# A change to a kernel

A Trainium2 kernel in raw Bass. Each change is traced through the code before it is run; then its result is given, and at the end why.

## The kernel

This version passes the check below. Parts that the changes do not touch are left out, as marked.

~~~python
import math
from contextlib import ExitStack
import concourse.bass as bass
from concourse import mybir
ALU = mybir.AluOpType
ACT = mybir.ActivationFunctionType
AX = mybir.AxisListType
F32 = mybir.dt.float32
F32R = mybir.dt.float32r
I32 = mybir.dt.int32
U8 = mybir.dt.uint8
P = 128
BANK = 512
Q32 = 32
HI, LO = 0, 1
PASSES = ((HI, HI), (HI, LO), (LO, HI))
# ... lines 17 to 19 left out
):
    NB, T, D = x.shape
    S = ctx_in.shape[1]
    HD = q_weight.shape[2]
    H = q_weight.shape[1]
    HID = w_gate.shape[0]
    DC = D // P
    G = H * HD // P
    HG = P // HD
    TOK = NB * T
    NT = TOK // P
# ... lines 31 to 33 left out
    NJ = HID // P
# ... lines 35 to 40 left out
    WK = HID * D // (NB // 2) // P
    W_EXACT = 256
    assert (T, HD, D, S, NB) == (Q32, Q32, BANK, SF + 1, Q32) and RL <= 288
    RLP = 288
    rel_dram = nc.dram_tensor("rel_scratch", (H, RLP), F32, kind="Internal").ap()
    with ExitStack() as keep:
        def sb(name, shape, dt=F32, stack=keep):
            return stack.enter_context(nc.sbuf_tensor(name, shape, dt))
        def sem(name):
            return keep.enter_context(nc.semaphore(name))
        bank = [keep.enter_context(nc.psum_tensor(f"bank{i}", [P, BANK], F32)) for i in range(8)]
        ident = sb("ident", [P, P])
        blockmask = sb("blockmask", [P, P])
        eye32 = sb("eye32", [P, Q32])
        halfneg = sb("halfneg", [P, P])
        xres = sb("xres", [P, NT, D])
# ... lines 57 to 72 left out
        ob_bc = sb("ob_bc", [P, D])
        ph1 = ExitStack()
        wkT = sb("wkT", [P, 2, DC, D], F32R, ph1)
        wvT = sb("wvT", [P, 2, DC, D], F32R, ph1)
        ctxn = sb("ctxn", [P, 2, DC, D], F32, ph1)
        V = sb("V", [P, 2, 4, D], F32, ph1)
# ... lines 79 to 98 left out
        wk_nat = Pn[:].rearrange("p a g s -> p (a g s)")[:, 0:DC * D].rearrange("p (c n) -> p c n", c=DC)
        wv_nat = PT[:].rearrange("p a c s -> p (a c s)")[:, 0:DC * D].rearrange("p (c n) -> p c n", c=DC)
        wq_nat = biasmask[:].rearrange("p a g s -> p (a g s)")[:, 0:DC * D].rearrange("p (c n) -> p c n", c=DC)
        wqT = V[:, 1]
        maskf_rel = maskf[:].rearrange("p b s -> p (b s)")[0:H, 0:RLP]
# ... lines 104 to 108 left out
        ph1.close()
        ph2 = ExitStack()
        vw = sb("vw", [P, DC, D], F32, ph2)
        ow_nat = sb("ow_nat", [P, DC, D], F32, ph2)
        owT = sb("owT", [P, DC, D], F32, ph2)
        w2 = sb("w2", [P, G, D], F32, ph2)
        wo_nat = sb("wo_nat", [P, DC, D], F32, ph2)
        qw = sb("qw", [P, DC, D], F32, ph2)
        woT = sb("woT", [P, DC, D], F32, ph2)
        xh_first = sb("xh_first", [P, 4, D], F32, ph2)
        sb("over_oT", [P, G, TOK], F32, ph2)
        q2T = sb("q2T", [P, G, TOK], F32, ph2)
# ... lines 121 to 128 stand in the diff
        lg2 = sb("lg2", [P, H, Q32], F32, ph2)
        e2 = sb("e2", [P, H, Q32], F32, ph2)
        p2 = sb("p2", [P, H, Q32], F32, ph2)
        p2T = sb("p2T", [P, H, Q32], F32, ph2)
        m2 = sb("m2", [P, H], F32, ph2)
        s2 = sb("s2", [P, H], F32, ph2)
# ... lines 135 to 140 stand in the diff
        oT2 = oT[:].rearrange("p g t b -> p g (t b)")
        xn2T = oT2
        xh = (xh_first, wo_nat)
        ph3 = ExitStack()
        wT = sb("wT", [P, 2, 3, 2, D], F32R, ph3)
        sb("over_w2", [P, G, D], F32, ph3)
        xn3T = sb("xn3T", [P, 2, DC, TOK], F32R, ph3)
        xh3 = sb("xh3", [P, NT, D], F32, ph3)
# ... lines 149 to 154 stand in the diff
            sem(n) for n in ("scan_in", "scanned", "wtop_made", "wtop_filled", "wide_made"))
        wk_in, wv_in, wq_in, x_in, tail_in, xr_in, bias_in = (
            sem(n) for n in ("wk_in", "wv_in", "wq_in", "x_in", "tail_in", "xr_in", "bias_in"))
        rel_in, rel_out, relb_in = (sem(n) for n in ("rel_in", "rel_out", "relb_in"))
        ctx_in_s = [sem(f"ctx_in{i}") for i in range(2)]
        mask_in = sem("mask_in")
        const_made = sem("const_made")
        passed = sem("passed")
        pool_step = sem("pool_step")
        split_filled, hi_made, lo_made = sem("split_filled"), sem("hi_made"), sem("lo_made")
        wq_filled, wq_made = sem("wq_filled"), sem("wq_made")
        xt_filled, xt_made = sem("xt_filled"), sem("xt_made")
# ... lines 167 to 180 left out
        ob_made = sem("ob_made")
        w_b_in = sem("w_b_in")
        w_in2 = sem("w_in2")
        ow_in = sem("ow_in")
        wt_filled, wt_made = sem("wt_filled"), sem("wt_made")
        m_filled, m_made = sem("m_filled"), sem("m_made")
        r1_filled, x1_made = sem("r1_filled"), sem("x1_made")
        xb_made = sem("xb_made")
        x2t_filled, x2t_made = sem("x2t_filled"), sem("x2t_made")
        q2_filled, q2_made = sem("q2_filled"), sem("q2_made")
        qn_filled, qn_made = sem("qn_filled"), sem("qn_made")
        dq_made, l_filled, l_read, e2_made, p2T_made, pbd_made = (
# ... lines 193 to 204 stand in the diff
        d_done, acc_filled, x3_made = sem("d_done"), sem("acc_filled"), sem("x3_made")
        out_stored = sem("out_stored")
        zero_made = sem("zero_made")
        N0 = DC + DC + 2
        F_CTX0, F_WV, F_TAIL = DC, 3 * DC, 4 * DC
        QN_BANK = (4, 7, 4, 7, 6, 7, 6, 7)
        O_BANK = (7, 2)
        KEYS_AFTER = (1, 3, 6, 7)
        ORDER = ((0, 0), (1, 0), (0, 1), (1, 1), (0, 2), (0, 3), (1, 2), (1, 3))
        block = keep.enter_context(nc.Block())
        def at(q):
            return F_CTX0 if isinstance(q, int) and q == 0 else N0 + 8 * q
        def wait_alone(eng, s, value):
            eng.wait_ge(s, value)
            eng.sem_inc(passed, 1)
        x_bt = x.rearrange("b t m -> (b t) m").rearrange("(i p) m -> p i m", p=P)
        @block.sync
        def _(sp):
            def w_nat(w):
                return w.rearrange("(c p) n -> p c n", p=P)
            def load_bias(src):
                sp.dma_start(ob_bc[:], src.rearrange("(o n) -> o n", o=1).to_broadcast([P, D])).then_inc(bc_in, 16)
            def load_ctx(q, par):
                for b in range(2):
                    sp.dma_start(ctxn[:, par, 2 * b:2 * b + 2, :],
                                 ctx_in[2 * q + b, 0:SF, :].rearrange("(c p) m -> p c m", p=P)
                                 ).then_inc(ctx_in_s[par], 16)
            def load_mask(q):
                for b in range(2):
                    for h in range(HG):
                        sp.dma_start(masku[h * T:(h + 1) * T, b, :], mask[2 * q + b, 0, :, :]
                                     ).then_inc(mask_in, 16)
            sp.dma_start(wk_nat, w_nat(wk)).then_inc(wk_in, 16)
            load_ctx(0, 0)
            sp.dma_start(wv_nat, w_nat(wv)).then_inc(wv_in, 16)
            sp.dma_start(xres[:], x_bt).then_inc(x_in, 16)
            sp.dma_start(wq_nat, w_nat(wq)).then_inc(wq_in, 16)
            sp.wait_ge(zero_made, 1)
            sp.dma_start(tail_nat[0:NB, :], ctx_in[:, SF, :]).then_inc(tail_in, 16)
            load_mask(0)
            load_bias(bo)
            sp.wait_ge(rel_out, 16)
            for t in range(T):
                src = bass.AP(rel_dram.tensor, T - 1 - t, [[RLP, HG], [HG * RLP, G], [1, S]])
                sp.dma_start(relbias[t:P:T, :, :], src).then_inc(relb_in, 16)
            sp.wait_ge(xt_filled, 8)
            for i in range(NT):
                for t in range(4):
                    sp.dma_start(xres[t * NB:(t + 1) * NB, i, :], x[:, 4 * i + t, :]).then_inc(xr_in, 16)
            sp.wait_ge(split_filled, F_TAIL + 2)
            sp.wait_ge(vt_filled, 3)
            load_ctx(1, 1)
            def next_ctx(q, par):
                wait_alone(sp, split_filled, N0 + 8 * q + 4)
                load_ctx(q + 2, par)
            def load_scan(q):
                for k, w in enumerate((w_gate, w_up, w_down)):
                    flat = w.rearrange("a b -> (a b)").rearrange("(s p k) -> p s k", p=P, k=WK)
                    sp.dma_start(w_scan[:, k:k + 1, :], flat[:, bass.ds(q, 1), :]).then_inc(scan_in, 16)
            def step(p, par, ctx_more):
                wait_alone(sp, bm_made, 2 * p + 2)
# ... lines 266 to 268 left out
                wait_alone(sp, scanned, p + 1)
# ... lines 270 to 273 left out
            with sp.Fori(0, (NPAIR - 4) // 2) as it:
                for u in range(2):
                    step(2 * it + u, u, True)
            for p in range(NPAIR - 4, NPAIR - 1):
                if p == NPAIR - 2:
                    sp.wait_ge(split_filled, N0 + 8 * (NPAIR - 1) + 4)
                    sp.dma_start(wo_nat[:], w_nat(wo)).then_inc(w_b_in, 16)
                    sp.dma_start(qw[:], q_weight.rearrange("(c p) h d -> p c (h d)", p=P)).then_inc(w_in2, 16)
                step(p, p % 2, False)
            last = NPAIR - 1
            sp.wait_ge(split_filled, N0 + 8 * last + 8)
            sp.dma_start(vw[:], v_weight.rearrange("(c p) h d -> p c (h d)", p=P)).then_inc(w_in2, 16)
            sp.dma_start(ow_nat[:], w_nat(out_w)).then_inc(ow_in, 16)
            sp.wait_ge(xb_made, NT)
            load_bias(out_b)
            sp.wait_ge(o_filled, 2 * NPAIR)
            def load_w(j, par):
                sp.dma_start(w_int[:, par, 0, :], w_gate[bass.ds(j * P, P), :]).then_inc(wi_in[par], 16)
                sp.dma_start(w_int[:, par, 1, :], w_up[bass.ds(j * P, P), :]).then_inc(wi_in[par], 16)
# ... lines 293 to 307 stand in the diff
                    sp.wait_ge(x3_made, k + 1)
                    for t in range(4):
                        sp.dma_start(out[:, 4 * k + t, :], xres[t * NB:(t + 1) * NB, k, :]
                                     ).then_inc(out_stored, 16)
            sp.wait_ge(out_stored, 16 * 4 * NT)
        @block.gpsimd
        def _(pool):
            step_n = [0]
            def link(ins):
                step_n[0] += 1
                ins.then_inc(pool_step, 1)
# ... lines 319 to 322 left out
            link(pool.memset(eye32[:], 0.0))
            pool.affine_select(out=ident[:], in_=ident[:], compare_op=ALU.not_equal, fill=1.0, base=0,
                               pattern=[[-1, P]], channel_multiplier=1).then_inc(const_made, 1)
            bm3 = blockmask[:].rearrange("p (h d) -> p h d", h=HG)
            link(pool.affine_select(out=bm3, in_=bm3, compare_op=ALU.is_ge, fill=0.0, base=0,
                                    pattern=[[-Q32, HG], [0, Q32]], channel_multiplier=1))
            link(pool.affine_select(out=bm3, in_=bm3, compare_op=ALU.is_ge, fill=0.0, base=Q32 - 1,
                                    pattern=[[Q32, HG], [0, Q32]], channel_multiplier=-1))
            for k in range(HG):
                link(pool.affine_select(out=eye32[:], in_=eye32[:], compare_op=ALU.not_equal, fill=1.0,
                                        base=-Q32 * k, pattern=[[-1, Q32]], channel_multiplier=1))
            pool.tensor_scalar(halfneg[:], blockmask[:], -0.5, None, ALU.mult).then_inc(const_made, 1)
            with nc.allow_non_contiguous_dma(reason="small bias rows, once"):
                for name_ap, w in ((bqc, bq), (bkc, bk), (bvc, bv)):
                    pool.dma_start(name_ap[:], w.rearrange("(g p) -> p g", p=P)).then_inc(bias_in, 16)
                rel_sb = qtmp[0:H, 0:RLP]
# ... lines 339 to 344 left out
            pool.tensor_scalar(bqs[:], bqc[:], SCALE, None, ALU.mult).then_inc(bq_made, 1)
# ... lines 346 to 348 left out
            def block_queries(q, first):
                if not first:
                    pool.wait_ge(s_filled, 8 * q)
                for b in range(2):
                    t3 = qtmp[:].rearrange("p (g h t) -> p g h t", g=G, h=HG)
                    for g in range(G):
                        src = qT[:, g, bass.ds((2 * q + b) * T, T)].unsqueeze(1).to_broadcast([P, HG, T])
                        ins = pool.tensor_tensor(t3[:, g], src, hmask, ALU.mult)
# ... lines 357 to 359 left out
                    pool.tensor_copy(qbd[:, HI, b], qf).then_inc(pool_step, 1)
                    wait_alone(pool, pool_step, step_n[0] + 6 * q + 3 * b + 2)
                    ins = pool.tensor_tensor(qbd[:, LO, b], qf, qbd[:, HI, b].bitcast(F32), ALU.subtract)
                    ins.then_inc(pool_step, 1)
                    pool.wait_ge(pool_step, step_n[0] + 6 * q + 3 * b + 3)
                for part in range(2):
                    ins = pool.tensor_copy(kT[:, part, :, :, SF],
                                           ktail[:, part, :, bass.ds(2 * q, 2)])
                ins.then_inc(qbd_made, 1)
            def bias_and_mask(q, first):
                wait_alone(pool, mask_in, 16 * 2 * HG * (q + 1))
                pool.tensor_scalar(maskf[:], masku[:], -1.0, 3.0e38, ALU.add, ALU.mult).then_inc(ktail_made, 1)
                wait_alone(pool, ktail_made, 2 * q + 1)
                pool.tensor_scalar(maskf[:], maskf[:], 4.0, None, ALU.mult).then_inc(ktail_made, 1)
                wait_alone(pool, ktail_made, 2 * q + 2)
                for b in range(2):
                    if not first:
                        pool.wait_ge(s_biased, 8 * q)
                    pool.tensor_tensor(biasmask[:, b], relbias[:],
                                       maskf[:, b].unsqueeze(1).to_broadcast([P, G, S]), ALU.add
                                       ).then_inc(bm_made, 1)
            def add_tail(p, p1):
                wait_alone(pool, otail_made, p1)
                wait_alone(pool, o_moved, 2 * p1)
                pair = oT[:, :, :, bass.ds(2 * p, 2)]
                pool.tensor_tensor(pair, pair, otail[:].rearrange("p b g t -> p g t b"), ALU.add
# ... lines 386 to 393 left out
            with pool.Fori(1, NPAIR) as q:
# ... lines 395 to 397 left out
            for i in range(NT):
# ... lines 399 to 401 left out
                pool.tensor_tensor(xres[:, i, :], xres[:, i, :], ob_bc[:], ALU.add).then_inc(xb_made, 1)
# ... lines 403 to 406 left out
            for i in range(NT):
                pool.wait_ge(q2_made, 4 * (i // 4) + 4)
                if i >= 2:
                    pool.wait_ge(l_filled, i - 1)
                src = q2T[:, :, i * P:(i + 1) * P].rearrange("p g (n s) -> p g n s", n=4)
                for h in range(HG):
                    ins = pool.tensor_copy(q2bd[h * Q32:(h + 1) * Q32, i % 2, :, :, h, :],
                                           src[h * Q32:(h + 1) * Q32])
                ins.then_inc(q2bd_made, 1)
                if i == 3:
                    pool.wait_ge(xh_made, 2 * NT)
                    pool.wait_ge(bc_in, 32)
                    pool.wait_ge(q2bd_made, 4)
                    for j in range(NT):
# ... lines 421 to 437 stand in the diff
                for n, (a, b) in enumerate(passes):
                    ins = pe.matmul(dst, lhs(a), rhs(b), start=first and n == 0, stop=last and n == len(passes) - 1)
                return ins
            def turn(q, par, m):
                pe.wait_ge(lo_made, at(q) + m - 1)
                for i in range(4):
                    ins = pe.transpose(bank[m % 2][:, i * P:(i + 1) * P],
                                       ctxn[:, par, i, m * P:(m + 1) * P], ident[:])
                ins.then_inc(split_filled, 1)
            def keys(q, g):
                pe.wait_ge(lo_made, at(q) + 4 + max(g - 1, 0))
# ... lines 449 to 481 left out
            def attend(p, par, b, first=False, more=True):
# ... lines 483 to 485 left out
                else:
                    pe.wait_ge(v_made, 4 * p + (8 if more else 4))
# ... lines 488 to 501 left out
            def step(p, par, first=False, more=True):
# ... lines 503 to 506 left out
                        keys(q, KEYS_AFTER.index(n))
                if not first:
                    pe.wait_ge(o_moved, 2 * p)
                for i in range(4):
                    values(q, i, False)
                    probs_turn(p, i // 2, i % 2)
                if more:
                    ctx_wait(p + 2, par)
                    turn(p + 2, par, 0)
                tail(p)
                if more:
                    turn(p + 2, par, 1)
# ... lines 519 to 527 stand in the diff
                    pe.wait_ge(lo_made, fill - 1)
                for c in range(DC):
                    ins = pe.transpose(bank[fill % 2][:, c * P:(c + 1) * P], cols_of(nat, c), ident[:])
                ins.then_inc(split_filled, 1)
            pe.wait_ge(wk_in, 16)
            for k in range(DC):
                turn_rows(k, wk_nat, lambda nat, c: nat[:, c, k * P:(k + 1) * P])
            ctx_wait(0, 0)
            for m in range(DC):
                turn(0, 0, m)
            for g in range(G):
                keys(0, g)
# ... lines 540 to 589 left out
            for m in range(DC):
                turn(1, 1, m)
            step(0, 0, first=True)
            with pe.Fori(0, (NPAIR - 4) // 2) as it:
                for u in range(2):
                    step(2 * it + 1 + u, (1 + u) % 2)
            step(NPAIR - 3, 1)
            step(NPAIR - 2, 0, more=False)
# ... lines 598 to 622 left out
            attend(last, 1, 1, more=False)
# ... lines 624 to 659 left out
            def turn_q2(i):
                pe.wait_ge(q2_made, 4 * (i // 4) + 4)
                if i >= 2:
                    pe.wait_ge(qn_made, i - 1)
                for g in range(G):
                    ins = pe.transpose(bank[QN_BANK[i]][:, g * P:(g + 1) * P],
                                       q2T[:, g, i * P:(i + 1) * P], ident[:])
                ins.then_inc(qn_filled, 1)
            def logits2(i):
# ... lines 669 to 675 left out
                pe.matmul(L[:], halfneg[:], dq[:, i % 2].rearrange("p h s -> p (h s)"), start=True, stop=False,
                          skip_group_check=True)
                for n in range(4):
                    for g in range(G):
                        ins = pe.matmul(L[n * Q32:(n + 1) * Q32, g * P:(g + 1) * P],
                                        q2T[:, g, i * P + n * Q32:i * P + (n + 1) * Q32],
# ... lines 682 to 684 left out
            def attend2(i):
# ... lines 686 to 688 left out
                for h in range(H):
                    g, r = divmod(h, HG)
                    ins = pe.matmul(bank[2][r * Q32:(r + 1) * Q32, g * P:(g + 1) * P],
                                    q2n[:, i, h * HD:(h + 1) * HD], pbd[:, h].rearrange("p n t -> p (n t)"),
                                    start=True, stop=True, skip_group_check=True)
                ins.then_inc(z_filled, 1)
            def project2(i):
                pe.wait_ge(z_moved, i + 1)
                if i == 0:
                    pe.wait_ge(qn_made, 4)
# ... lines 699 to 720 left out
            def turn_x3(half):
                pe.wait_ge(xh_made, 16 + 4 * half + 4)
                if half == 0:
                    pe.wait_ge(qn_made, NT)
# ... lines 725 to 734 left out
            def weights(n, par, w, first=False):
                if w == 0:
                    pe.wait_ge(wf_made, n + 1)
# ... lines 738 to 743 left out
                ins.then_inc(fw_filled, 1)
            def feed_forward(lhs_w, rhs_w):
                def gate_up(n, par, half, w, filled, freed):
# ... lines 747 to 749 left out
                    for k in range(DC):
                        ins = mm3(bank[2 + w][:], lambda a: wT[:, par, w, a, k * P:(k + 1) * P],
# ... lines 752 to 754 left out
                def down(n, par, first, last):
# ... lines 756 to 759 left out
                    for t in range(4):
                        ins = mm3(bank[4 + t][:], lambda a: hT[:, par, a, t * P:(t + 1) * P],
                                  lambda b: wT[:, par, 2, b, :], first, last, rhs_w)
                    ins.then_inc(d_done, 1)
                def ffn_step(n, par, half, prev, first_down=False, more=True):
                    if more:
                        weights(n + 1, 1 - par, 0)
                    gate_up(n, par, half, 0, g_filled, g_made)
                    if more:
                        weights(n + 1, 1 - par, 1)
                    gate_up(n, par, half, 1, u_filled, h_made)
                    if more:
                        weights(n + 1, 1 - par, 2)
                    if prev:
# ... lines 774 to 790 stand in the diff
                weights(0, 0, w)
            project2(NT - 1)
            turn_x3(0)
            pe.wait_ge(z_moved, NT)
            pe.wait_ge(x2_made, NT)
            pe.wait_ge(x3_lo, 4)
            pe.wait_ge(wide_made, 2)
            some_wide = pe.value_load(wide[0:1, 0:1], min_val=0, max_val=1)
            with pe.If(some_wide > 0):
                feed_forward(PASSES, PASSES)
            with pe.Else():
                feed_forward(((HI, HI), (HI, LO)), ((HI, HI), (LO, HI)))
        @block.scalar
        def _(act):
            def turn_hi(q, m):
                act.wait_ge(split_filled, at(q) + m + 1)
                act.copy(ctxT[:, HI, m, :], bank[m % 2][:]).then_inc(hi_made, 1)
            def keys_hi(q, g):
                act.wait_ge(split_filled, at(q) + 4 + g + 1)
                act.activation(kT[:, HI, g, :, 0:SF], bank[g % 2][:].rearrange("p (b s) -> p b s", b=2),
                               ACT.Identity, bias=bkc[:, g:g + 1]).then_inc(hi_made, 1)
            def values_out(q, par, i):
                act.wait_ge(v_filled, 4 * q + i + 1)
                act.copy(V[:, par, i, :], bank[2 + i % 2][:]).then_inc(v_made, 1)
            def weight_hi(dst, fill, k):
                act.wait_ge(split_filled, fill + 1)
                act.copy(dst[:, HI, k, :], bank[fill % 2][:]).then_inc(hi_made, 1)
            for k in range(DC):
                weight_hi(wkT, k, k)
            for m in range(DC):
                turn_hi(0, m)
# ... lines 822 to 831 left out
            for k in range(DC):
                act.wait_ge(wq_filled, k + 1)
                act.copy(wqT[:, k, :], bank[4 + k % 2][:]).then_inc(wq_made, 1)
            act.wait_ge(split_filled, F_TAIL + 1)
            act.copy(ctailT[:, HI], bank[F_TAIL % 2][:].rearrange("p (k r) -> p k r", k=DC)).then_inc(hi_made, 1)
            act.wait_ge(vt_filled, 1)
            act.wait_ge(tail_in, 16)
            act.copy(vt_sb, bank[4][:]).then_inc(vt_made, 1)
            act.wait_ge(vt_filled, 2)
            act.copy(tkeys_sb, bank[5][:]).then_inc(vt_made, 1)
# ... lines 842 to 849 left out
            for g in range(G):
                ins = act.activation(ktail[:, HI, g, :], bank[(F_TAIL + 1) % 2][:, g * P:g * P + NB], ACT.Identity,
# ... lines 852 to 854 left out
            act.copy(vtailT[:].rearrange("p b g -> p g b"),
# ... lines 856 to 863 left out
            def out_move(p, b):
                act.wait_ge(o_filled, 2 * p + b + 1)
                for h in range(HG):
                    rows = slice(h * Q32, (h + 1) * Q32)
                    src = bank[O_BANK[b]][rows, :].rearrange("p (g h t) -> p g h t", g=G, h=HG)[:, :, h, :]
                    ins = act.copy(oT[rows, :, :, bass.ds(2 * p + b, 1)], src.unsqueeze(3))
                ins.then_inc(o_moved, 1)
            for m in range(DC):
                turn_hi(1, m)
            def step(p, par, more=True):
                keys_hi(p + 1, 0)
                keys_hi(p + 1, 1)
                exps(p, 0)
                keys_hi(p + 1, 2)
                keys_hi(p + 1, 3)
                exps(p, 1)
# ... lines 880 to 889 stand in the diff
            with act.Fori(0, (NPAIR - 4) // 2) as it:
                for u in range(2):
                    step(2 * it + 1 + u, (1 + u) % 2)
            step(NPAIR - 3, 1)
            step(NPAIR - 2, 0, more=False)
            last = NPAIR - 1
            def weight_out(n):
                dst, k = (woT, owT, w2)[n // DC], n % DC
                act.wait_ge(wt_filled, n + 1)
                act.copy(dst[:, k, :], bank[n % 2][:]).then_inc(wt_made, 1)
            for n in range(4):
# ... lines 901 to 911 left out
                act.activation(std[:, 4 * half:4 * half + 4], ve[:, 4 * half:4 * half + 4], ACT.Sqrt
                               ).then_inc(ln_std, 1)
            def x2t_out(half):
                for k in range(DC):
                    n = DC * half + k
                    act.wait_ge(x2t_filled, n + 1)
                    act.copy(xn2T[:, k, half * BANK:(half + 1) * BANK], bank[n % 2][:]).then_inc(x2t_made, 1)
            def q2_out(half, groups):
                for g in groups:
                    n = G * half + g
                    act.wait_ge(q2_filled, n + 1)
# ... lines 923 to 929 stand in the diff
                    act.wait_ge(y_filled, i)
                act.copy(zT[:].rearrange("p g c -> p (g c)"), bank[2][:]).then_inc(z_moved, 1)
            def exps2(i):
                act.wait_ge(l2_made, i + 1)
                act.activation(e2[:], lg2[:], ACT.Exp, scale=2.0 * INV).then_inc(e2_made, 1)
            def pbd_out(i):
                act.wait_ge(p2T_made, i + 1)
                if i >= 1:
                    act.wait_ge(z_filled, i)
                for n in range(4):
                    rows = slice(n * Q32, (n + 1) * Q32)
                    ins = act.copy(pbd[rows, :, n, :], p2T[rows, :, :])
                ins.then_inc(pbd_made, 1)
            def x3_out(half):
                for k in range(DC):
# ... lines 945 to 947 left out
                    act.copy(xn3T[:, HI, k, half * BANK:(half + 1) * BANK], b[:]).then_inc(x3_hi, 1)
# ... lines 949 to 957 left out
            q2_out(1, (1,))
            act.wait_ge(zero_made, 3)
            pbd_out(0)
            q2_out(1, (2, 3))
            for i in range(NT):
                if i < 4:
                    qn_out(4 + i)
                if i + 1 < NT:
                    exps2(i + 1)
                z_out(i)
                if i + 1 < NT:
# ... lines 969 to 1004 stand in the diff
            ln_n = [0]
            xh_n = [0]
            def link(ins):
                ln_n[0] += 1
                ins.then_inc(ln_step, 1)
                dve.wait_ge(ln_step, ln_n[0])
            def newton(r):
                link(dve.reciprocal(r0[:, r], std[:, r]))
                link(dve.tensor_tensor(r1[:, r], r0[:, r], r0[:, r], ALU.mult))
                link(dve.tensor_tensor(r2[:, r], r1[:, r], ve[:, r], ALU.mult))
                link(dve.tensor_scalar(r1[:, r], r2[:, r], -0.5, 1.5, ALU.mult, ALU.add))
                link(dve.tensor_tensor(rstd[:, r], r1[:, r], r0[:, r], ALU.mult))
            def layernorm(tiles, dst, slot, stds):
# ... lines 1018 to 1025 left out
                dve.tensor_scalar(ve[:, r], mv[:, r, 1], EPS, None, ALU.add).then_inc(ln_var, 1)
                dve.wait_ge(ln_std, stds)
                newton(r)
                for i in tiles:
                    dve.tensor_scalar(dst[:, i - slot, :], xres[:, i, :], mv[:, i, 0:1], rstd[:, i:i + 1],
                                      ALU.subtract, ALU.mult).then_inc(xh_made, 1)
            def turn_lo(q, m):
                dve.wait_ge(hi_made, at(q) + m + 1)
                dve.tensor_tensor(ctxT[:, LO, m, :], bank[m % 2][:], ctxT[:, HI, m, :].bitcast(F32), ALU.subtract
                                  ).then_inc(lo_made, 1)
            def keys_lo(q, g):
                dve.wait_ge(hi_made, at(q) + 4 + g + 1)
                dve.scalar_tensor_tensor(kT[:, LO, g, :, 0:SF], bank[g % 2][:].rearrange("p (b s) -> p b s", b=2),
                                         bkc[:, g:g + 1], kT[:, HI, g, :, 0:SF].bitcast(F32),
                                         ALU.add, ALU.subtract).then_inc(lo_made, 1)
            def weight_lo(dst, fill, k):
                dve.wait_ge(hi_made, fill + 1)
                dve.tensor_tensor(dst[:, LO, k, :], bank[fill % 2][:], dst[:, HI, k, :].bitcast(F32), ALU.subtract
# ... lines 1044 to 1055 left out
            dve.tensor_tensor(ctailT[:, LO], bank[F_TAIL % 2][:].rearrange("p (k r) -> p k r", k=DC),
                              ctailT[:, HI].bitcast(F32), ALU.subtract).then_inc(lo_made, 1)
# ... lines 1058 to 1062 left out
            for g in range(G):
                ins = dve.scalar_tensor_tensor(ktail[:, LO, g, :], bank[(F_TAIL + 1) % 2][:, g * P:g * P + NB],
                                               bkc[:, g:g + 1], ktail[:, HI, g, :].bitcast(F32), ALU.add, ALU.subtract)
            ins.then_inc(lo_made, 1)
            def bias_in_(p, n):
# ... lines 1068 to 1071 left out
                dve.tensor_tensor(Pn[:, b, g, 0:S], bank[4 + n % 2][:, 0:S], biasmask[:, b, g, :], ALU.add
                                  ).then_inc(s_biased, 1)
            def maxes(p, b):
                dve.wait_ge(s_biased, 8 * p + 6 + 2 * b)
                dve.tensor_reduce(nmax[:, b, :], Pn[:, b, :, 0:S], AX.X, ALU.max, negate=True).then_inc(max_made, 1)
            def norm(p, b):
# ... lines 1078 to 1080 left out
                for g in range(G):
                    ins = dve.tensor_scalar(Pn[:, b, g, 0:S], Pn[:, b, g, 0:S], rsum[:, b, g:g + 1], None, ALU.mult)
# ... lines 1083 to 1088 left out
            def step(p, first=False, keys_more=True, turn_more=True):
# ... lines 1090 to 1104 left out
                dve.tensor_tensor(ptdiag[:], Pn[:, :, :, SF].unsqueeze(3).to_broadcast([P, 2, G, T]),
                                  eye32[:].unsqueeze(1).unsqueeze(1).to_broadcast([P, 2, G, T]), ALU.mult
# ... lines 1107 to 1109 left out
                dve.tensor_reduce(wmax[:, bass.ds(p, 1)], w_scan[:], AX.XY, ALU.max,
# ... lines 1111 to 1118 left out
                dve.tensor_tensor(otail[:], bank[4][:, 0:2 * G * T].rearrange("p (b g t) -> p b g t", b=2, g=G),
                                  vtailT[:, bass.ds(2 * p, 2), :].unsqueeze(3).to_broadcast([P, 2, G, T]), ALU.mult
# ... lines 1121 to 1126 left out
            with dve.Fori(1, NPAIR - 2) as p:
# ... lines 1128 to 1131 left out
            dve.tensor_reduce(wtop[:], wmax[:], AX.X, ALU.max).then_inc(wtop_made, 1)
            dve.wait_ge(m_filled, 1)
            dve.scalar_tensor_tensor(mbd[:], bank[3][:].rearrange("p (g c) -> p g c", g=G), INV,
                                     blockmask[:].unsqueeze(1).to_broadcast([P, G, P]), ALU.mult, ALU.mult
                                     ).then_inc(m_made, 1)
            dve.wait_ge(wtop_filled, 1)
            dve.tensor_reduce(wtop1[:], bank[6][0:1, 0:P], AX.X, ALU.max).then_inc(wide_made, 1)
# ... lines 1139 to 1141 left out
            for g in range(G):
                dve.tensor_scalar(oT2[:, g, :], oT2[:, g, :], bvc[:, g:g + 1], None, ALU.add).then_inc(ob_made, 1)
            def ln_start(half):
# ... lines 1145 to 1148 left out
                dve.tensor_scalar(ve[:, lo:lo + 4], mv[:, lo:lo + 4, 1], EPS, None, ALU.add).then_inc(ln_var, 1)
# ... lines 1150 to 1152 left out
            def ln_end(half, dst):
                lo = 4 * half
                for i in range(lo, lo + 4):
                    dve.tensor_scalar(dst[:, i - lo, :], xres[:, i, :], mv[:, i, 0:1], rstd[:, i:i + 1],
                                      ALU.subtract, ALU.mult).then_inc(xh_made, 1)
# ... lines 1158 to 1161 left out
            for i in range(NT):
                dve.wait_ge(r1_filled, i + 1)
                dve.wait_ge(xb_made, i + 1)
                dve.tensor_tensor(xres[:, i, :], bank[2 + i % 2][:], xres[:, i, :], ALU.add).then_inc(x1_made, 1)
                dve.wait_ge(x1_made, i + 1)
                link(dve.bn_stats(stats[:, i, :], xres[:, i, :]))
                if i == 3:
                    ln_tiles(0, xh_first, 2)
            ln_tiles(1, wo_nat, 3)
            steps = [0]
            def link2(ins):
                steps[0] += 1
                ins.then_inc(dve2, 1)
                dve.wait_ge(dve2, steps[0])
            def hs(ap):
# ... lines 1177 to 1199 stand in the diff
                                  ALU.add).then_inc(l_read, 1)
# ... lines 1201 to 1208 stand in the diff
                link2(dve.tensor_tensor(p2[:], e2[:], hs(rs2[:]), ALU.mult))
                if i:
                    dve.wait_ge(pbd_made, i)
                dve.transpose(p2T[:].rearrange("p h s -> p (h s)"), p2[:].rearrange("p h s -> p (h s)")
                              ).then_inc(p2T_made, 1)
                if i + 2 < NT:
                    norms(i + 2)
                if i == 7:
                    ln_rstd(0, 4)
                    ln_end(0, xh3[:, 0:4])
                if i >= 1:
                    block2_out(i - 1)
                if i == 5:
                    ln_start(0)
            def x3_low(half):
                cols = slice(half * BANK, (half + 1) * BANK)
                for k in range(DC):
                    b = bank[4 + k] if half else bank[5 + k % 2]
# ... lines 1227 to 1240 stand in the diff
                    dve.wait_ge(h_lo, n)
                dve.scalar_tensor_tensor(hf[:], bank[3][:], WSCALE, sg[:], ALU.mult, ALU.mult).then_inc(h_made, 1)
                dve.wait_ge(h_hi, n + 1)
# ... lines 1244 to 1250 stand in the diff
            x3_low(0)
# ... lines 1252 to 1266 stand in the diff
                    dve.scalar_tensor_tensor(xres[:, i, :], bank[4 + t][:], WSCALE, xres[:, i, :],
                                             ALU.mult, ALU.add).then_inc(x3_made, 1)
_INS = ["x", "ctx_1024", "mask_Bx1xSxS2_bf1", "L0_xattn_Wq", "L0_xattn_bq", "L0_xattn_Wk", "L0_xattn_bk",
        "L0_xattn_Wv", "L0_xattn_bv", "L0_xattn_Wo", "L0_xattn_bo", "L0_xattn_rel_emb", "L0_attn_q_weight",
        "L0_attn_v_weight", "L0_attn_out_w", "L0_attn_out_b", "L0_ffn_w_gate", "L0_ffn_w_up", "L0_ffn_w_down"]
_OUTS = [((32, 32, 512), "float32")]
def kernel(**inputs):
    import numpy as _np
    import concourse.bacc as _bacc
    from concourse.bass_utils import run_bass_kernel_spmd as _run
    nc = _bacc.Bacc("TRN2", target_bir_lowering=False, num_devices=1)
# ... lines 1278 to 1289 left out
~~~

## The check

Each version is built for the chip and then run in the instruction-level simulator with its race detector on. The run must end, and the outputs must be finite and agree with the reference within bounds. A version can fail by a data race, a semaphore race, a deadlock, NaN or inf, wrong values, a read of memory that it has not written, or a refusal by the build. The simulator fills memory that was never written with NaN and refuses most reads of bytes that still belong to an earlier tile. The race detector takes semaphore waits and drains, with what follows from them, as order. Queue order serves between TensorE's matmuls and transposes, except in the row-tile case below; on another engine it does not order a compute instruction's write after an earlier compute instruction's read, whatever the distance. It also counts as data races, when nothing orders them, two engines on one PSUM bank and 32-partition quadrant, reads included; two matmuls from different row tiles of one tiling mode into one bank and quadrant; and two Pool instructions in which different Q7 cores both read or both write the same 16 partitions, the cores being counted from each operand's start partition. A wait on an engine's compute instruction covers its earlier compute instructions. Most reads of SBUF or PSUM bytes last written under another tensor's name are refused, padding included.

## Change 1, to the kernel above

~~~diff
--- before.py
+++ after.py
@@ -121,8 +121,8 @@
         q2n = sb("q2n", [P, NT, D], F32, ph2)
         mbd = sb("mbd", [P, G, P], F32, ph2)
         q2bd = sb("q2bd", [P, 2, G, 4, HG, Q32], F32, ph2)
-        sq = sb("sq", [P, D], F32, ph2)
-        qsq = sb("qsq", [P, H], F32, ph2)
+        sq = sb("sq", [P, 2, D], F32, ph2)
+        qsq = sb("qsq", [P, NT, H], F32, ph2)
         hqsq = sb("hqsq", [P, 2, H], F32, ph2)
         dq = sb("dq", [P, 2, H, Q32], F32, ph2)
         lg = sb("lg", [P, H, Q32], F32, ph2)
@@ -135,6 +135,7 @@
         rs2 = sb("rs2", [P, H], F32, ph2)
         pbd = sb("pbd", [P, H, 4, Q32], F32, ph2)
         zT = sb("zT", [P, G, P], F32, ph2)
+        sb("under_w_saved", [P, 816], F32, ph2)
         w_int = sb("w_int", [P, 2, 3, D], I32, ph2)
         w_f = sb("w_f", [P, 2, 3, D], F32, ph2)
         ph2.close()
@@ -149,6 +150,7 @@
         sg = sb("sg", [P, BANK], F32, ph3)
         hf = sb("hf", [P, BANK], F32, ph3)
         hT = sb("hT", [P, 2, 2, BANK], F32R, ph3)
+        w_saved = sb("w_saved", [P, NJ, 3, D], F32, ph3)
         ph3.close()
         bc_in = sem("bc_in")
         scan_in, scanned, wtop_made, wtop_filled, wide_made = (
@@ -193,12 +195,13 @@
             sem(n) for n in ("dq_made", "l_filled", "l_read", "e2_made", "p2T_made", "pbd_made"))
         l2_made = sem("l2_made")
         q2bd_made = sem("q2bd_made")
+        sq_read = sem("sq_read")
         z_filled, z_moved = sem("z_filled"), sem("z_moved")
         dve2 = sem("dve2")
         y_filled, x2_made = sem("y_filled"), sem("x2_made")
         x3_filled, x3_hi, x3_lo = sem("x3_filled"), sem("x3_hi"), sem("x3_lo")
         wi_in = [sem(f"wi_in{i}") for i in range(2)]
-        wf_made = sem("wf_made")
+        wf_made, w_kept = sem("wf_made"), sem("w_kept")
         fw_filled, fw_hi, fw_lo = sem("fw_filled"), sem("fw_hi"), sem("fw_lo")
         g_filled, g_made = sem("g_filled"), sem("g_made")
         u_filled, h_made, h_hi, h_lo = sem("u_filled"), sem("h_made"), sem("h_hi"), sem("h_lo")
@@ -293,15 +296,12 @@
                 sp.dma_start(w_int[:, par, 2, :].rearrange("p (c k) -> p c k", c=DC),
                              w_down[:, bass.ds(j * P, P)].rearrange("(c p) k -> p c k", p=P)
                              ).then_inc(wi_in[par], 16)
-            for half in range(2):
-                for j in range(2):
-                    if half:
-                        sp.wait_ge(wf_made, half * NJ + j - 1)
-                    load_w(j, j)
-                with sp.Fori(0, (NJ - 2) // 2) as it:
-                    for u in range(2):
-                        wait_alone(sp, wf_made, 2 * it + (half * NJ + u + 1))
-                        load_w(2 * it + (u + 2), u)
+            for j in range(2):
+                load_w(j, j)
+            with sp.Fori(0, (NJ - 2) // 2) as it:
+                for u in range(2):
+                    wait_alone(sp, wf_made, 2 * it + (u + 1))
+                    load_w(2 * it + (u + 2), u)
             for half in range(2):
                 for i in range(4):
                     k = 4 * half + i
@@ -421,17 +421,16 @@
                         pool.tensor_tensor(xres[:, j, :], xres[:, j, :], ob_bc[:], ALU.add).then_inc(xb_made, 1)
                     pool.wait_ge(xb_made, 2 * NT)
             pool.wait_ge(q2bd_made, NT)
-            def convert(n, j2, half, par):
-                pool.wait_ge(wi_in[par], 48 * j2 + 48 * (half * NJ // 2 + 1))
+            def convert(n, j2, par):
+                pool.wait_ge(wi_in[par], 48 * j2 + 48)
                 if not (isinstance(n, int) and n < 2):
                     wait_alone(pool, fw_filled, 3 * n - 3)
                 pool.tensor_copy(w_f[:, par], w_int[:, par]).then_inc(wf_made, 1)
-            for half in range(2):
-                for j in range(2):
-                    convert(half * NJ + j, 0, half, j)
-                with pool.Fori(0, (NJ - 2) // 2) as it:
-                    for u in range(2):
-                        convert(2 * it + (half * NJ + 2 + u), it + 1, half, u)
+            for j in range(2):
+                convert(j, 0, j)
+            with pool.Fori(0, (NJ - 2) // 2) as it:
+                for u in range(2):
+                    convert(2 * it + (2 + u), it + 1, u)
         @block.tensor
         def _(pe):
             def mm3(dst, lhs, rhs, first, last, passes=PASSES):
@@ -519,9 +518,8 @@
                 attend(p, par, 0, first)
                 if more:
                     turn(p + 2, par, 2)
+                    turn(p + 2, par, 3)
                 attend(p, par, 1)
-                if more:
-                    turn(p + 2, par, 3)
             pe.wait_ge(const_made, 2)
             def turn_rows(fill, nat, cols_of):
                 if fill >= 2:
@@ -774,17 +772,18 @@
                         down(n - 1, 1 - par, first_down, False)
                 for half in range(2):
                     base = half * NJ
-                    ffn_step(base, 0, half, False)
+                    turned = half == 0
+                    ffn_step(base, 0, half, False, more=turned)
                     if half:
                         pe.wait_ge(x3_made, 4)
                     else:
                         turn_x3(1)
-                    ffn_step(base + 1, 1, half, True, first_down=True)
+                    ffn_step(base + 1, 1, half, True, first_down=True, more=turned)
                     with pe.Fori(0, (NJ - 4) // 2) as it:
                         for u in range(2):
-                            ffn_step(2 * it + (base + 2 + u), u, half, True)
-                    ffn_step(base + NJ - 2, 0, half, True)
-                    ffn_step(base + NJ - 1, 1, half, True, more=half == 0)
+                            ffn_step(2 * it + (base + 2 + u), u, half, True, more=turned)
+                    ffn_step(base + NJ - 2, 0, half, True, more=turned)
+                    ffn_step(base + NJ - 1, 1, half, True, more=False)
                     down(base + NJ - 1, 1, False, True)
             pe.wait_ge(l_read, NT)
             for w in range(3):
@@ -880,10 +879,11 @@
                 for i in range(4):
                     values_out(p + 1, 1 - par, i)
                 if more:
-                    for m in range(3):
-                        turn_hi(p + 2, m)
+                    turn_hi(p + 2, 0)
+                    turn_hi(p + 2, 1)
                 out_move(p, 0)
                 if more:
+                    turn_hi(p + 2, 2)
                     turn_hi(p + 2, 3)
                 out_move(p, 1)
             step(0, 0)
@@ -923,7 +923,10 @@
                     act.copy(q2T[:, g, half * BANK:(half + 1) * BANK], bank[5 + n % 2][:]).then_inc(q2_made, 1)
             def qn_out(i):
                 act.wait_ge(qn_filled, i + 1)
-                act.copy(q2n[:, i, :], bank[QN_BANK[i]][:]).then_inc(qn_made, 1)
+                act.copy(q2n[:, i, :], bank[QN_BANK[i]][:])
+                if i >= 2:
+                    act.wait_ge(sq_read, i - 1)
+                act.activation(sq[:, i % 2], bank[QN_BANK[i]][:], ACT.Square).then_inc(qn_made, 1)
             def z_out(i):
                 act.wait_ge(z_filled, i + 1)
                 if i >= 1:
@@ -969,36 +972,45 @@
                     pbd_out(i + 1)
                 if i == 5:
                     sqrt_(0, 4)
-            def w_hi(n, par, w):
+            def w_hi(n, par, w, saved=False):
+                if saved:
+                    act.wait_ge((g_filled, u_filled, d_done)[w], n - 1)
+                    act.copy(wT[:, par, w:w + 1, HI, :], w_saved[:, bass.ds(n - NJ, 1), w, :]).then_inc(fw_hi, 1)
+                    return
                 act.wait_ge(fw_filled, 3 * n + w + 1)
                 if w == 2 and not (isinstance(n, int) and n < 2):
                     act.wait_ge(d_done, n - 1)
                 act.copy(wT[:, par, w, HI, :], bank[(3 * par + w) % 2][:]).then_inc(fw_hi, 1)
-            def ffn_step(n, par, more=True, turned=False):
+            def ffn_step(n, par, more=True, saved=False, tokens=False):
                 if more:
-                    w_hi(n + 1, 1 - par, 0)
+                    w_hi(n + 1, 1 - par, 0, saved)
                 act.wait_ge(g_filled, n + 1)
                 if not (isinstance(n, int) and n < 1):
                     act.wait_ge(h_made, n)
                 act.activation(sg[:], bank[2][:], ACT.Silu, scale=WSCALE).then_inc(g_made, 1)
                 if more:
-                    w_hi(n + 1, 1 - par, 1)
+                    w_hi(n + 1, 1 - par, 1, saved)
                 act.wait_ge(h_made, n + 1)
                 act.copy(hT[:, par, HI, :], hf[:]).then_inc(h_hi, 1)
                 if more:
-                    w_hi(n + 1, 1 - par, 2)
-                if turned:
+                    w_hi(n + 1, 1 - par, 2, saved)
+                if tokens:
                     x3_out(1)
             for w in range(3):
                 w_hi(0, 0, w)
             x3_out(0)
             sqrt_(1, 5)
-            ffn_step(0, 0, turned=True)
+            ffn_step(0, 0, tokens=True)
             ffn_step(1, 1)
-            with act.Fori(1, NJ - 1) as it:
+            with act.Fori(1, NJ // 2 - 1) as it:
                 for u in range(2):
                     ffn_step(2 * it + u, u)
-            ffn_step(2 * NJ - 2, 0)
+            ffn_step(NJ - 2, 0)
+            ffn_step(NJ - 1, 1, saved=True)
+            with act.Fori(NJ // 2, NJ - 1) as it:
+                for u in range(2):
+                    ffn_step(2 * it + u, u, saved=True)
+            ffn_step(2 * NJ - 2, 0, saved=True)
             ffn_step(2 * NJ - 1, 1, more=False)
         @block.vector
         def _(dve):
@@ -1177,23 +1189,25 @@
                 return ap.unsqueeze(2).to_broadcast([P, H, Q32])
             def squares(i):
                 dve.wait_ge(qn_made, i + 1)
-                link2(dve.tensor_tensor(sq[:], q2n[:, i, :], q2n[:, i, :], ALU.mult))
-                link2(dve.tensor_reduce(qsq[:], sq[:].rearrange("p (h d) -> p h d", h=H), AX.X, ALU.add))
+                dve.tensor_reduce(qsq[:, i, :], sq[:, i % 2].rearrange("p (h d) -> p h d", h=H), AX.X, ALU.add
+                                  ).then_inc(sq_read, 1)
             def norms(i):
+                dve.wait_ge(sq_read, i + 1)
                 if i >= 2:
                     dve.wait_ge(l_filled, i - 1)
-                dve.tensor_tensor(dq[:, i % 2], hs(qsq[:]), eye32[:].unsqueeze(1).to_broadcast([P, H, Q32]),
+                dve.tensor_tensor(dq[:, i % 2], hs(qsq[:, i, :]), eye32[:].unsqueeze(1).to_broadcast([P, H, Q32]),
                                   ALU.mult).then_inc(dq_made, 1)
-                link2(dve.tensor_scalar(hqsq[:, i % 2], qsq[:], -0.5, None, ALU.mult))
+                link2(dve.tensor_scalar(hqsq[:, i % 2], qsq[:, i, :], -0.5, None, ALU.mult))
             def block2_out(i):
                 dve.wait_ge(y_filled, i + 1)
                 dve.wait_ge(xb_made, NT + i + 1)
                 dve.tensor_tensor(xres[:, i, :], bank[3 + i % 2][:], xres[:, i, :], ALU.add).then_inc(x2_made, 1)
                 dve.wait_ge(x2_made, i + 1)
                 link(dve.bn_stats(stats[:, i, :], xres[:, i, :]))
-            for i in range(2):
+            for i in range(4):
                 squares(i)
-                norms(i)
+                if i < 2:
+                    norms(i)
             for i in range(NT):
                 dve.wait_ge(l_filled, i + 1)
                 dve.tensor_tensor(lg[:], bank[i % 2][:].rearrange("p (h s) -> p h s", h=H), hs(hqsq[:, i % 2]),
@@ -1201,8 +1215,8 @@
                 dve.wait_ge(l_read, i + 1)
                 link2(dve.tensor_reduce(m2[:], lg[:], AX.X, ALU.max))
                 dve.tensor_tensor(lg2[:], lg[:], hs(m2[:]), ALU.subtract).then_inc(l2_made, 1)
-                if i + 2 < NT:
-                    squares(i + 2)
+                if 4 <= i + 3 < NT:
+                    squares(i + 3)
                 dve.wait_ge(e2_made, i + 1)
                 link2(dve.tensor_reduce(s2[:], e2[:], AX.X, ALU.add))
                 link2(dve.reciprocal(rs2[:], s2[:]))
@@ -1227,14 +1241,18 @@
                     dve.wait_ge(x3_hi, 4 * half + k + 1)
                     dve.tensor_tensor(xn3T[:, LO, k, cols], b[:], xn3T[:, HI, k, cols].bitcast(F32),
                                       ALU.subtract).then_inc(x3_lo, 1)
-            def w_lo(n, par, w):
+            def w_lo(n, par, w, saved=False):
                 dve.wait_ge(fw_hi, 3 * n + w + 1)
-                dve.tensor_tensor(wT[:, par, w, LO, :], bank[(3 * par + w) % 2][:], wT[:, par, w, HI, :].bitcast(F32),
+                if not saved:
+                    dve.tensor_copy(w_saved[:, bass.ds(n, 1), w, :], bank[(3 * par + w) % 2][:].unsqueeze(1)
+                                    ).then_inc(w_kept, 1)
+                whole = w_saved[:, bass.ds(n - NJ, 1), w, :] if saved else bank[(3 * par + w) % 2][:].unsqueeze(1)
+                dve.tensor_tensor(wT[:, par, w:w + 1, LO, :], whole, wT[:, par, w:w + 1, HI, :].bitcast(F32),
                                   ALU.subtract).then_inc(fw_lo, 1)
-            def ffn_step(n, par, more=True):
+            def ffn_step(n, par, more=True, saved=False):
                 if more:
-                    w_lo(n + 1, 1 - par, 0)
-                    w_lo(n + 1, 1 - par, 1)
+                    w_lo(n + 1, 1 - par, 0, saved)
+                    w_lo(n + 1, 1 - par, 1, saved)
                 dve.wait_ge(u_filled, n + 1)
                 dve.wait_ge(g_made, n + 1)
                 if not (isinstance(n, int) and n < 1):
@@ -1244,7 +1262,7 @@
                 dve.tensor_tensor(hT[:, par, LO, :], hf[:], hT[:, par, HI, :].bitcast(F32), ALU.subtract
                                   ).then_inc(h_lo, 1)
                 if more:
-                    w_lo(n + 1, 1 - par, 2)
+                    w_lo(n + 1, 1 - par, 2, saved)
             for w in range(3):
                 w_lo(0, 0, w)
             block2_out(NT - 1)
@@ -1252,15 +1270,17 @@
             ln_tiles(1, xh3[:, 4:8], 5)
             for half in range(2):
                 base = half * NJ
-                ffn_step(base, 0)
+                if half:
+                    dve.wait_ge(w_kept, 3 * NJ)
+                ffn_step(base, 0, saved=half)
                 if half == 0:
                     x3_low(1)
-                ffn_step(base + 1, 1)
+                ffn_step(base + 1, 1, saved=half)
                 with dve.Fori(1, NJ // 2 - 1) as it:
                     for u in range(2):
-                        ffn_step(2 * it + (base + u), u)
-                ffn_step(base + NJ - 2, 0)
-                ffn_step(base + NJ - 1, 1, more=half == 0)
+                        ffn_step(2 * it + (base + u), u, saved=half)
+                ffn_step(base + NJ - 2, 0, saved=half)
+                ffn_step(base + NJ - 1, 1, more=half == 0, saved=True)
                 dve.wait_ge(d_done, base + NJ)
                 for t in range(4):
                     i = 4 * half + t
~~~

### Trace

1. The diff, in order.
 - `sq` grows to [P,2,D] and `qsq` to [P,NT,H].
 - A pad `under_w_saved` goes before `w_int`. `w_saved` [P,NJ,3,D] is added in ph3 after `hT`.
 - New semaphores are `sq_read` and `w_kept`.
 - SP loads weights for one half only (`wi_in`, `wf_made`), and Pool converts one half only.
 - On PE, `turn(p+2,par,3)` moves before `attend(p,par,1)`, and weight turns happen in half 0 only.
 - ACT reorders `turn_hi` 2, makes squares from the `QN_BANK` banks, and reads saved weights in half 1.
 - DVE shortens `squares`, moves it earlier, and writes and reads `w_saved`.

2. Layout. G=4, HG=4, H=16, NT=8, D=512.
 - ph2: eight 8192 tensors give 65536. `over_oT`, `q2T` and `q2n` give 114688. `mbd` gives 116736, `q2bd` 133120, `sq` 137216, `qsq` 137728, `hqsq` 137856 and `dq` 141952.
 - `lg`, `lg2`, `e2`, `p2` and `p2T` give 152192. Three 64-byte tensors give 152384, `pbd` 160576, `zT` 162624 and the pad (3264) 165888. `w_int` ends at 178176 and `w_f` at 190464.
 - ph3: `wT` 24576, `over_w2` 32768, `xn3T` 65536, `xh3` 81920, `sg` and `hf` 86016, `hT` 94208. `w_saved` starts there, at 6144 bytes per j.
 - NJ is not printed. The loops need it even. The pad only matters above 11, so 12 is taken as likely, and `w_saved` then ends at 167936.

3. Is there room? The printed persistent tensors are 16384+3*512+128+2048 = 20096, which makes 210560. The partition has about 208 KiB, so about 2,200 bytes remain for the small tensors in hidden lines 57 to 72. The printed statistics (`stats` perhaps 192 bytes, `mv` 64, `ve` 32) are tiny. The exact sum cannot be formed.

4. `w_saved` runs 2048 bytes into `w_int`: slice n=11, w=2 lies at 165888, over `w_int[:,0,0]`. Is that a clash?
 - The last reader of that half is `convert(10)`, and the last load there is j=10.
 - DVE writes the slice after `fw_hi` 36. That follows PE's fill, which waited `wf_made` 12, and this covers `convert(10)` and `convert(11)`.
 - SP no longer loads anything in half 1, so those bytes belong to `w_saved` from then on.

5. `w_saved` over the ph2 tensors. Slice 0 (94208 to 100352) covers the end of `q2T` and `q2n[0]`.
 - PE issues `weights(0,...)` after `pe.wait_ge(l_read, NT)`, behind its logits and, by the printed order, its attention products. The DVE write follows `fw_filled`, then `fw_hi`.
 - Pool's reads of `q2T` precede its converts, which the weights wait for through `wf_made`.
 - ACT's own reads and writes of `lg2`, `p2T` and `pbd` precede its `fw_hi`.
 - `zT` at 160576 is met only by slice 10 or later. `project2(7)` has ended by then, because `block2_out(NT-1)` waits `y_filled` 8.

6. Weight loading. Each load adds 48 to `wi_in[par]`; `convert` waits 48*j2+48: 48, then 96 at it=0, and 288 at the last trip (it=4). SP waits `wf_made` 2*it+u+1 before load j=2*it+u+2, which is `convert(j-2)`. Pool waits `fw_filled` 3n-3 before refilling `w_f[par]`, so turn n-2 is complete.

7. Turns on PE and ACT.
 - PE runs turn0, tail, turn1, attend0, turn2, turn3, attend1. Turn 3 waits `lo_made` at+2, that is lo 0 and 1.
 - ACT gives hi 0 and 1, then `out_move(p,0)` (needs attend0), then hi 2 and 3, then `out_move(p,1)`.
 - Nothing ahead of lo 1 in the printed lines needs attend1. Part of the DVE step is hidden. `next_ctx` still waits for four turns, so the count N0+8q+4 keeps its meaning.

8. Squares. `qn_out(i)` copies, waits `sq_read` i-1, writes `sq[i%2]` and increments `qn_made`.
 - i=2 waits 1, so square 0 has been reduced. i=7 waits 6, so square 5 has been reduced. A wait on `qn_made` also covers the unmarked copy of `q2n`. `Square` from PSUM into fp32 SBUF is legal, and the Trainium skill's page "ScalarE: Activation LUTs" lists it.
 - DVE: squares 0 to 3 first, then at i=1 to 4 squares 4 to 7. `norms(i+2)` waits `sq_read` i+3: 3 at i=0, 5 at i=2 (square 4 was made at i=1), 8 at i=5 (square 7 was made at i=4).

9. Can the earlier squares lock up?
 - Squares(4) at i=1 needs `qn_out(4)`, which ACT issues before `exps2(1)`. DVE's next wait already needs that, so no new edge arises. The same pairing holds for 5 to 7.
 - Squares(3) now precedes `l2_made` 1. This needs `qn_out(3)` ahead of `exps2(0)` on ACT, and PE turn 3 ahead of any wait on `l_read` 1. Both lie in omitted lines (949 to 957 and the PE schedule). ACT's printed tail after them holds no `qn_out` below 4.
 - `turn_q2(3)` itself waits only `qn_made` 2. No printed line makes a cycle.

10. Saved weights on ACT. At step 11, `w_hi(12,0,w,True)` waits 11 on `g_filled`, `u_filled` or `d_done`. These are exactly gate, up and down of n=10, the last readers of `wT[:,0,w]`.
 - At step 12, w=2 waits `d_done` 12, and down(11) closed half 0. At step 13 it waits 13, and PE does down(12) inside step 13.
 - At the last, n=23 waits 22 in step 22, where down(21) stands.
 - Loops: 2..9, 10, 11, then Fori 6..10 gives 12..21, then 22 and 23. Every n occurs once.
 - The data: ACT has waited `h_made` after DVE stored slice 0, which covers the store.

11. Saved weights on DVE. `w_lo(n)` waits `fw_hi` 3n+w+1; ACT increments it for saved and unsaved weights alike.
 - At half 0's last step `saved=True` gives index 12-12=0. The store is ordered before this read through `h_made`, ACT and `fw_hi`.
 - Half 1 waits `w_kept` 36 = 3*12, and 36 stores were made (n=0..11). Index n-NJ runs 1 to 11.
 - Shapes are [P,1,D] on both sides. Only one PSUM operand is used, and the store stands before the `fw_lo` increment, so a refill gated on `fw_lo` covers it.

12. PE feed-forward. `more=turned` stops turns after n=11, so `fw_filled` ends at 36. ACT no longer waits on it for n of 12 and more. Banks 0 and 1 stay idle in half 1. Hidden `gate_up` waits presumably count `fw_lo`, which still climbs to 72. Saved values are exact fp32 copies, so the numbers match.

13. Weighing. No printed line yields a race, a cycle or a wrong slot. The riskiest new access is the `w_saved` overlay on `w_int`, closed by `pe.wait_ge(wf_made, n + 1)` with the `fw_filled` and `fw_hi` chain. Left open are the narrow space and the unseen order of `qn_out(3)` against `exps2(0)`. The forecast is that the version passes.

Verdict before the run: it passes the check (chance of passing: 76 in 100).

### Result

The version passed the check.

## Why change 1 passed

A near version failed with a data race:

~~~text
PsumBankConflict: PSUM bank conflict (core 0): DVE READ(bank0) and the earlier Activation READ(bank0) both use PSUM bank 0, partitions 0-31, and nothing orders them: the earlier instruction is Activation instruction #573 and engine DVE is only synchronized with Activation instructions through #571.
Prior Instruction I-4837 : ACT TensorCopy wait:S[fw_filled]>=1 out=[dt.float32r@wT_set:[[6144, 128], [1, 512]]] in=[dt.float32@bank0_set:[[512, 128], [1, 512]]]  update:S[fw_hi]++1
Current Instruction I-5814 : DVE TensorCopy wait:S[fw_filled]>=1 out=[dt.float32@w_saved_set:[[18432, 128], [1, 512]]] in=[dt.float32@bank0_set:[[512, 128], [1, 512]]]  update:S[w_kept]++1
~~~

From that version to this one:

~~~diff
--- before.py
+++ after.py
@@ -1243,9 +1243,8 @@
                                       ALU.subtract).then_inc(x3_lo, 1)
             def w_lo(n, par, w, saved=False):
+                dve.wait_ge(fw_hi, 3 * n + w + 1)
                 if not saved:
-                    dve.wait_ge(fw_filled, 3 * n + w + 1)
                     dve.tensor_copy(w_saved[:, bass.ds(n, 1), w, :], bank[(3 * par + w) % 2][:].unsqueeze(1)
                                     ).then_inc(w_kept, 1)
-                dve.wait_ge(fw_hi, 3 * n + w + 1)
                 whole = w_saved[:, bass.ds(n - NJ, 1), w, :] if saved else bank[(3 * par + w) % 2][:].unsqueeze(1)
                 dve.tensor_tensor(wT[:, par, w:w + 1, LO, :], whole, wT[:, par, w:w + 1, HI, :].bitcast(F32),
~~~

The easiest place to break is the new read of the weight bank in `w_lo`. ACT copies `bank[(3 * par + w) % 2]` into `wT` HI. DVE now reads the same bank twice, once to fill `w_saved` and once for the subtraction. `dve.wait_ge(fw_hi, 3 * n + w + 1)` stands ahead of both reads, and ACT raises `fw_hi` when its copy completes, so the two engines are never on the bank together.

In the near version the save waited only for `fw_filled`, which PE raises when the turned weights are ready. That same value also releases ACT. The message shows this pair: ACT TensorCopy from `bank0`, waiting `fw_filled` >= 1 and raising `fw_hi`, and DVE TensorCopy from `bank0` into `w_saved`, also waiting `fw_filled` >= 1. The `fw_hi` wait came only after the save.

The deciding rule is that two engines on one PSUM bank and quadrant must be ordered, even when both only read. The check and the message state it. The Trainium skill's PSUM page agrees: a ScalarE read with a VectorE read of one bank and quadrant raised `PSUM_COLLISION` in every measured execute.

On a chip. No chip run of this version is shown, and a pass in the simulator leaves that open.

The trace in hindsight. The forecast was right. One detail is false: step 9 says that `turn_q2(3)` waits only `qn_made` 2, but the printed code has it wait `q2_made` 4 as well, which the listed waits leave out. Step 11 came closest to the main risk: it cites `w_lo(n)` waiting `fw_hi` 3n+w+1, but uses this as a count and never asks whether ACT and DVE could read the bank together, so the main risk went unnamed. Step 13 ranks the `w_saved` overlay first instead.

Step 2 took NJ = 12 as likely. The near message supports it: a partition step of 18432 elements over 3 × 512 is 12. Step 3 could not total the space, with lines 57 to 72 left out; the pass shows that it fits. Step 9 rested on left-out lines for `qn_out(3)` against `exps2(0)`; the pass settles that no deadlock follows. Step 12 presumed the hidden `gate_up` waits.

To carry over. When a change adds a second engine's read of a PSUM bank, check that it waits for the other reader's completion and not only for the fill that releases both.
